# A change to a kernel

A Trainium2 kernel in raw Bass. Each change is traced through the code before it is run; then its result is given, and at the end why.

## The kernel

This version passes the check below. Parts that the changes do not touch are left out, as marked.

~~~python
import concourse.bass as bass
from concourse import mybir
from contextlib import ExitStack
# ... lines 4 to 10 stand in the diff
    TPB = S // P
    HC = H // P
    NH = 16
    D = H // NH
    E, _, GU = gate_up.shape
    I = GU // 2
    K = 8
# ... lines 18 to 30 stand in the diff
    SCALE = 1.0 / float(D) ** 0.5
    EPS = 1e-5
# ... lines 33 to 39 stand in the diff
        def sb(name, shape, dt=FP32):
            return ctx.enter_context(nc.sbuf_tensor(name, shape, dt))
        def sem(name):
            return ctx.enter_context(nc.semaphore(name))
        arena = sb("arena", [P, E * EW])
        x_sb = sb("x_sb", [P, B * TPB, H])
        gbB = sb("gbB", [P, B, H])
# ... lines 47 to 58 stand in the diff
                n = 1
                for d in shape:
                    n *= d
                w = n * (2 if dt in (BF16, FP16) else 4) // 4
                v = whole[0:parts, cur[0]:cur[0] + w]
                cur[0] += w
                assert cur[0] <= limit
                v = v if dt == FP32 else v.bitcast(dt)
                names = "abcde"[:len(shape)]
                if len(shape) == 1:
                    return v
                return v.rearrange("p (" + " ".join(names) + ") -> p " + " ".join(names), **dict(zip(names, shape)))
            return take
        ffn = region(stage, 0, stage.shape[1])
        xe = ffn([NXE, ROW])
        xeT = ffn([2, HC * CAP])
        tanhg = ffn([2, I])
        hid0 = ffn([2, I])
# ... lines 77 to 83 stand in the diff
        probT = scratch([2, 4 * SC])
        v_aug = scratch([TPB, NH, 32])
        qT = scratch([NH // 2, S], FP16)
        att_sb = scratch([2, 512])
        att_tok = scratch([TPB, H])
        attT = scratch([HC, S])
# ... lines 90 to 92 left out
        h2T = scratch([HC, S])
# ... lines 94 to 96 left out
        h1T = scratch([HC, S])
# ... lines 98 to 105 left out
        before = region(arena, EARLY * EW, EARLY * EW + 2 * 4 * SC)
        wmod_sb = before([HC, 6 * H])
        at = EARLY * EW + 2 * 4 * SC + TPB * NH * 32
        before = region(arena, at, at + NH * S // 4)
        bias_p = before([3, P], BF16, parts=4 * H // P)
        at += NH * S // 4
        before = region(arena, at, at + 8 * H)
        bias_f = before([2, P], parts=4 * H // P)
        early = region(stage, 0, stage.shape[1])
# ... lines 115 to 117 left out
        ye_ring = [ye_more[:, n, :] for n in range(5)] + kz_part[4:8] + kz_part[0:4]
        ye_ring += [rows[:, t, 0:H] for t in range(TPB)] + [zero_row[:, 0:H]]
        sent = early([2, TPB, ROW])
        sent_idx = early([2, TPB, K], U32)
        rows2 = early([TPB, ROW])
        slot_idx2 = early([TPB, K], U32)
# ... lines 124 to 128 left out
        onesb = sb("onesb", [P, P], BF16)[:, :]
# ... lines 130 to 132 left out
        condT = sb("condT", [P, 4, HC, B])
        modT = sb("modT", [P, 4, B])
        modT2 = sb("modT2", [P, 4, B])
        stats = sb("stats", [P, B * TPB, 6])
        mv1 = sb("mv1", [P, B * TPB, 2])
        neg_mean = sb("neg_mean", [P, B * TPB])
        dump = h2T
        rs1 = sb("rs1", [P, 4, B * TPB])
        mv2 = sb("mv2", [P, TPB, 2])
        rs2 = sb("rs2", [P, 4, TPB])
        rmax = sb("rmax", [P, TPB, NH])
        negr = early([TPB, NH])
        neg2 = early([TPB, P // NH, NH], BF16)
        negT = early([S], BF16)
        rden = sb("rden", [P, TPB, NH])
        logit = early([TPB, E])
        logit_rep = early([TPB, E])
        top8 = sb("top8", [P, TPB, K])
        exp8 = sb("exp8", [P, TPB, K])
        sum8 = sb("sum8", [P, TPB])
        sel = early([TPB, E], BF16)
        seen = early([TPB + 1, E], BF16)
        code = early([2, TPB, E])
        code8 = sb("code8", [P, TPB, K])
        slot_idx = sb("slot_idx", [P, TPB, K], U32)
        bank = [ctx.enter_context(nc.psum_tensor(f"bank{i}", [P, 512], FP32)) for i in range(8)]
# ... lines 159 to 173 left out
        s_fill = sem("slots_filled")
        s_zero = sem("zero_row_ready")
# ... lines 176 to 237 left out
        g_free = sem("rows_free")
        g_scat = sem("rows_scattered")
# ... lines 240 to 246 stand in the diff
        a_tg = sem("tanh_gate_ready")
        a_w = sem("gate_weight_ready")
# ... lines 249 to 252 left out
        v_ye = sem("expert_out_ready")
        s_tr = sem("token_row_loaded")
        v_pick = sem("tokens_of_slots_compared")
        v_gate = sem("own_gate_ready")
        a_high = sem("own_high_ready")
# ... lines 258 to 284 stand in the diff
            return bank[{"attT": (6, 3), "o": (7, 1), "h2T": (0, 2), "router": (7, 1)}[what][alt]]
        def probs_last(n):
            return probT[:, :, :].rearrange("p a c -> p (a c)")[:, (n % 6) * 512:(n % 6 + 1) * 512]
        def tiles(ts):
            return slice(ts[0], ts[-1] + 1)
        def own_rows(b):
            return isinstance(b, int) and b == B - 2
        def rows_of(b):
            return rows2 if own_rows(b) else rows
        def slots_of(b):
            return slot_idx2 if own_rows(b) else slot_idx
        def wait_rows_free(eng, b):
            eng.wait_ge(g_free, (1, 2, 1, 3)[b] if isinstance(b, int) else b + 1)
        r2 = rope2.rearrange("p (t h) -> p t h", t=TPB)
        def rope_part(t, n):
            return (rope1[:, t, n * H:(n + 1) * H].rearrange("p (h o d) -> p h o d", h=NH, o=1)
                    .broadcast_to([P, NH, 2, D]))
        block = ctx.enter_context(nc.Block())
        def linker(eng, chain):
            n = [0]
            def link(ins):
                n[0] += 1
                ins.then_inc(chain, 1)
                eng.wait_ge(chain, n[0])
            def clear():
                eng.sem_clear(chain)
                n[0] = 0
            return link, clear
        @block.sync
        def _(sp):
            wm = wmod.rearrange("(k p) n -> p k n", p=P)
            xr = x.rearrange("b (t p) h -> p (b t) h", p=P)
            sp.dma_start(x_sb[:, 0:TPB, :], xr[:, 0:TPB, :]).then_inc(s_x0, 16)
            sp.dma_start(condT[:, 0, :, :], cond).then_inc(s_ct, 16)
            sp.dma_start(wmod_sb[:, :, 0:2 * H], wm[:, :, 0:2 * H]).then_inc(s_m0, 16)
            sp.dma_start(bias_f[:, 0, :], bias).then_inc(s_bias, 16)
# ... lines 321 to 323 left out
            sp.dma_start(tok[:, :], token_ids).then_inc(s_rt, 16)
            sp.dma_start(x_sb[:, TPB:, :], xr[:, TPB:, :]).then_inc(s_x, 16)
# ... lines 326 to 332 left out
            def load_experts(e0, n, s):
                some = bass.ds(e0, n)
# ... lines 335 to 337 left out
                sp.dma_start(expert_w[0:I, some, HC * (GU + 1):EW],
                             down[some, :, :].rearrange("e i h -> i e h")).then_inc(s, 16)
            sp.wait_ge(s_zero, 1)
            def fill_slots(n):
                sp.dma_start(slot_rows[n * 1024:(n + 1) * 1024, :].rearrange("(e c) r -> c e r", c=CAP),
                             zero_row[:, None, :].broadcast_to([P, 8, ROW])).then_inc(s_fill, 16)
# ... lines 344 to 347 left out
            sp.wait_ge(s_md, 16)
            sp.dma_start(gaB, mod_dram[None, :, H:2 * H].broadcast_to([P, B, H])).then_inc(s_mb, 16)
# ... lines 350 to 361 stand in the diff
            load_experts(EARLY, AFTER_PV, s_lw[1])
            sp.wait_ge(p_o, B + 1)
            load_experts(EARLY + AFTER_PV, AFTER_O - AFTER_PV, s_lw[2])
# ... lines 365 to 393 stand in the diff
            sp.wait_ge(s_out, 16 * B)
        @block.gpsimd
        def _(pool):
            link, clear = linker(pool, gch)
            last_slot = nc.gpsimd.to_reg(SLOTS - 1)
# ... lines 399 to 402 left out
            link(nc.gpsimd.tensor_copy(bias_p[:, 1, :], bias_f[:, 1, :]))
            link(nc.gpsimd.tensor_tensor(bias_f[:, 0, :], bias_f[:, 1, :], bias_p[:, 1, :], ALU.subtract))
# ... lines 405 to 415 stand in the diff
            pool.wait_ge(v_xn, 1)
            nc.gpsimd.memset(kz[:, :, :].bitcast(FP32), 0.0)
            pool.wait_ge(s_c, 16)
            nc.gpsimd.tensor_copy(ident16, ident)
# ... lines 420 to 422 left out
            nc.gpsimd.tensor_copy(identb, ident)
# ... lines 424 to 426 left out
            nc.gpsimd.tensor_copy(pickb[:, :, :], cst[:, 4 * P:4 * P + NH, None].broadcast_to([P, NH, P])).then_inc(g_csts, 1)
            pool.wait_ge(s_w2, 32)
            def router_columns(e0, e1):
                for k in range(HC):
                    c = k * (GU + 1) + GU
# ... lines 432 to 438 stand in the diff
                    pool.wait_ge(v_neg, B + 1)
                elif n in (2, 3, 4, 5, 6, 7, 8, 9):
# ... lines 441 to 476 left out
            def scatter(b):
                src, idx = rows_of(b), slots_of(b)
# ... lines 479 to 486 left out
                for t in range(TPB):
# ... lines 488 to 490 left out
                    for k in range(K):
                        if b < B - 2:
                            beside(b, K * t + k)
                        elif b == B - 2:
                            beside_last_attention(K * t + k)
                        pool.indirect_dma_start(
                            slot_rows, bass.IndirectOffsetOnAxis(ap=idx[:, t, k:k + 1], axis=0),
                            src[:, t, :], None, bounds_check=last_slot,
                            oob_is_err=False).then_inc(g_last[k] if (b, t) == (B - 1, TPB - 1) else g_scat, 16)
                        if b < B - 2 and (t, k) == (0, 0):
                            fresh_rows((1, B - 1)[b]).then_inc(g_free, 1)
# ... lines 502 to 519 stand in the diff
            act.wait_ge(s_ct, 16)
            nc.scalar.activation(condT[:, 1, :, :], condT[:, 0, :, :], ACT.Tanh, scale=0.5).then_inc(a_tanh, 1)
# ... lines 522 to 528 left out
            def front(it):
                act.wait_ge(p_xnT, it + 1)
                for k in range(HC):
                    nc.scalar.activation(h1T[:, k, :], bank[3][:, k * S:(k + 1) * S], ACT.Identity,
                                         bias=modT[:, k, bass.ts(it, 1)], scale=modT[:, 2 + k, bass.ts(it, 1)]).then_inc(a_h1T, 1)
# ... lines 534 to 537 left out
            def softmax(b, it):
                n = 0
                for g in range(4):
                    if g >= 2:
                        act.wait_ge(p_pv, 4 * b + g - 1)
                    for part in range(3):
                        act.wait_ge(p_s2, 12 * b + n + 1)
                        dst = probT[:, g % 2, part * 512:(part + 1) * 512]
                        nc.scalar.activation(dst, bank[4 + n % 3][:, :], ACT.Exp, scale=SCALE).then_inc(a_exp, 1)
# ... lines 547 to 576 left out
            def h2_copy(b, ts, n, alt):
                act.wait_ge(p_h2T, n)
                q = slice(ts[0] * P, (ts[-1] + 1) * P)
                for k in range(HC):
                    src = back_bank("h2T", alt)[:, k * S:(k + 1) * S]
                    nc.scalar.activation(h2T[:, k, q], src[:, q], ACT.Identity, bias=modT2[:, k, bass.ds(b, 1)],
                                         scale=modT2[:, HC + k, bass.ds(b, 1)]).then_inc(a_h2T, 1)
            def rows_copy(b, ts, n, alt):
# ... lines 585 to 587 left out
                nc.scalar.activation(rows_of(b)[:, tiles(ts), 0:H], src[:, tiles(ts), :], ACT.Copy).then_inc(a_rows, 1)
# ... lines 589 to 593 left out
            def negs(it):
                act.wait_ge(p_negT, it + 1)
                nc.scalar.activation(negT, bankb[0][:, 0:S], ACT.Copy).then_inc(a_negT, 1)
            def statistics(n0, n1):
# ... lines 598 to 601 left out
                for n in range(n0, n1):
                    last = nc.scalar.activation(dump[:, n % TPB, :], x_sb[:, n, :], ACT.Square, scale=1.0 / float(H) ** 0.5,
                                                bias=neg_mean[:, n:n + 1], accum_out=mv1[:, n, 1:2])
# ... lines 605 to 662 left out
            with act.Fori(1, B - 1) as it:
                clear()
                one_round(it, True)
            clear()
# ... lines 667 to 682 left out
            h2_normalise(B - 1, (1,), B + 1)
            h2_copy(B - 1, (1,), B + 1, 1)
# ... lines 685 to 691 stand in the diff
                    if not (first and j < 2):
                        act.wait_ge(p_gu, s - 1)
                    nc.scalar.activation(xeT[:, j % 2, :], bank[j % 2][:, 0:HC * CAP], ACT.Copy).then_inc(a_xeT, 1)
# ... lines 695 to 708 stand in the diff
                    if not (first and j < 4):
                        act.wait_ge(p_ye, s - 3)
                    nc.scalar.activation(hidT[:, q % 2, :], bank[4 + q % 2][0:I, 0:CAP], ACT.Copy).then_inc(a_hidT, 1)
            for j in range(GRP):
                expert_steps(0, j, True, False)
            with act.Fori(1, E // GRP - 1) as i:
                for j in range(GRP):
                    expert_steps(i, j, False, False)
            def high_of_own(e):
                n, q = e - ADDED, e % GRP
                act.wait_ge(p_ye, e + 1)
                act.wait_ge(v_gate, n + 1)
                nc.scalar.activation(own_high[:, n, :], bank[6 + q % 2][:, 0:H], ACT.Copy,
                                     scale=own_gate[:, n:n + 1]).then_inc(a_high, 1)
            def mid_of_own(e):
                n = e - ADDED
                act.wait_ge(v_ye, e + 1)
# ... lines 726 to 732 stand in the diff
                    mid_of_own(s - 4)
        @block.tensor
        def _(pe):
            mm = nc.tensor.matmul
            def keep_warm(n, idle=bank[0]):
                for _ in range(n):
                    mm(idle[:, :], onesb, onesb[:, None, :].broadcast_to([P, 4, P]), start=True, stop=True)
# ... lines 740 to 757 left out
            def mod_transpose():
                pe.wait_ge(v_mod, 1)
                nc.tensor.transpose(bank[7][0:B * 2 * HC, P:2 * P], gates.rearrange("p b n -> p (b n)"),
                                    ident).then_inc(p_modR, 1)
# ... lines 762 to 770 left out
            def qkv(it, t, what=(0, 1)):
                pe.wait_ge(a_h1T, HC * (it + 1))
                for n in what:
                    dst, c0, c1 = ((bank[1 + t][:, :], 0, 2 * H), (bank[3][:, t * H:(t + 1) * H], 2 * H, 3 * H))[n]
# ... lines 775 to 778 left out
                    mm(dst, ones3, bias3[:, c0:c1], start=False, stop=True).then_inc((p_qkv, p_v)[n], 1)
# ... lines 780 to 864 left out
            def o_proj(ts, n, alt):
                pe.wait_ge(a_attT, n)
                for t in ts:
                    dst = back_bank("o", alt)[:, t * H:(t + 1) * H]
# ... lines 869 to 892 left out
            def ranks(ts, n, alt):
                pe.wait_ge(v_sel, n)
                for t in ts:
                    dst = back_bank("router", alt)[:, 256 + t * E:256 + (t + 1) * E]
# ... lines 897 to 1048 left out
            pe.wait_ge(v_slot, TPB * B)
            keep_warm(30, bank[4])
            pe.wait_ge(g_scat, 16 * K * (B * TPB - 1))
# ... lines 1052 to 1066 stand in the diff
                    pe.wait_ge(a_xeT, s)
                    if not (first and j < 3):
                        pe.wait_ge(v_hid, s - 2)
                        pe.wait_ge(a_w, s - 2)
                    for k in range(HC):
                        last = mm(bank[2 + q % 2][:, 0:GU + 1], xeT[:, q % 2, k * CAP:(k + 1) * CAP],
                                  expert_w[:, s - 1, k * (GU + 1):(k + 1) * (GU + 1)], start=k == 0, stop=k == HC - 1)
                    last.then_inc(p_gu, 1)
                if not (first and j < 2) and not (last_ and j > 1):
                    q = (j - 2) % GRP
                    pe.wait_ge(v_hid, s - 1)
                    if not (first and j < 4):
                        pe.wait_ge(a_hidT, s - 3)
                    nc.tensor.transpose(bank[4 + q % 2][0:I, 0:CAP], hid[:, q % 2, :], ident).then_inc(p_hidT, 1)
                if not (first and j < 3):
                    q = (j - 3) % GRP
                    pe.wait_ge(a_hidT, s - 2)
                    if not (first and j < 5):
                        pe.wait_ge(v_ye, s - 4)
                    mm(bank[6 + q % 2][:, 0:H], hidT[:, q % 2, :], expert_w[0:I, s - 3, HC * (GU + 1):EW],
                       start=True, stop=True).then_inc(p_ye, 1)
            for j in range(GRP):
                expert_steps(0, j, True, False)
            with pe.Fori(1, EARLY // GRP) as i:
                for j in range(GRP):
                    expert_steps(i, j, False, False)
# ... lines 1093 to 1101 stand in the diff
            pe.wait_ge(a_xeT, E)
            pe.wait_ge(v_hid, E)
            for b in range(B):
                for t in range(TPB):
                    dst = bank[b][:, t * H:(t + 1) * H]
                    of = b * S + t * P
                    for n in range(NPICK):
                        if (b, t) == (0, 0):
                            pe.wait_ge(v_low, n + 1)
                        for y in (own_high, own_mid, own_low):
                            last = mm(dst, picked[:, n, of:of + P], y[:, n, :], start=n == 0 and y is own_high,
                                      stop=n == NPICK - 1 and y is own_low)
                last.then_inc(p_late, 1)
        @block.vector
        def _(dve):
            link, clear = linker(dve, vch)
            V = nc.vector
            V.memset(onesb, 1.0).then_inc(v_ones, 1)
            dve.wait_ge(a_tanh, 1)
            link(V.scalar_tensor_tensor(condT[:, 2, :, :], condT[:, 1, :, :], 1.0, condT[:, 0, :, :], ALU.add, ALU.mult))
            V.tensor_scalar(condT[:, 3, :, :], condT[:, 2, :, :], 0.5, None, ALU.mult).then_inc(v_silu, 1)
            def statistics(n0, n1):
                for n in range(n0, n1):
                    link(V.bn_stats(stats[:, n, :], x_sb[:, n, :]))
                for n in range(n0, n1):
                    link(V.bn_aggr(mv1[:, n, :], stats[:, n, :]))
                V.tensor_scalar(rs1[:, 0, n0:n1], mv1[:, n0:n1, 1], EPS, None, ALU.add).then_inc(v_var1, 1)
            def refine(rs):
                link(V.scalar_tensor_tensor(rs[:, 1, :], rs[:, 2, :], -0.5, rs[:, 2, :], ALU.mult, ALU.mult))
                link(V.tensor_tensor(rs[:, 1, :], rs[:, 1, :], rs[:, 0, :], ALU.mult))
# ... lines 1132 to 1136 left out
            def modulation_front():
# ... lines 1138 to 1140 left out
                V.tensor_scalar(modT[:, 2:4, :], modv[:, 2:4, :], 1.0, None, ALU.add).then_inc(v_modT, 1)
            def modulation_columns():
# ... lines 1143 to 1151 left out
                V.scalar_tensor_tensor(g, mod_t[:, 1, :, :], 0.25, mod_t[:, 0, :, :], ALU.max,
                                       ALU.mult).then_inc(v_mod, 1)
# ... lines 1154 to 1162 left out
            def rope_tile(it, t):
# ... lines 1164 to 1175 left out
                V.tensor_tensor(rope1[:, t, :], rope1[:, t, :], rope2, ALU.add).then_inc(v_rope, 1)
# ... lines 1177 to 1186 left out
            def maxima(it, n0, n1):
                for n in range(n0, n1):
# ... lines 1189 to 1194 left out
                    V.tensor_reduce(rmax[:, qt, h0:h0 + 2 * nh - 1:2], src, AX.X, ALU.max).then_inc(v_max, 1)
# ... lines 1196 to 1201 left out
            def attention_out(b, ts, banks):
                for t in ts:
# ... lines 1204 to 1206 left out
                    dst = att_tok[:, t, :].rearrange("p (m par d) -> p par m d", par=2, d=D)
                    V.tensor_tensor(dst, src[:, :, 0:D].rearrange("p (par m) d -> p par m d", par=2),
                                    rden[:, t, :].rearrange("p (par m o) -> p par m o", par=2, o=1).broadcast_to([P, 2, NH // 2, D]),
                                    ALU.mult).then_inc(v_att, 1)
            def residual(b, ts, n, alt):
# ... lines 1212 to 1214 left out
                xb = x_sb[:, bass.ds(TPB * b + ts[0], len(ts)), :]
                link(V.tensor_tensor(r2[:, for_all, :], back_bank("o", alt)[:, :].rearrange("p (t h) -> p t h", t=TPB)[:, for_all, :],
                                     mrow(b, ts), ALU.mult))
                link(V.tensor_tensor(xb, xb, r2[:, for_all, :], ALU.add))
                for t in ts:
                    link(V.bn_stats(stats[:, t, :], x_sb[:, TPB * b + t, :]))
                for t in ts:
                    link(V.bn_aggr(mv2[:, t, :], stats[:, t, :]))
                V.tensor_scalar(rs2[:, 0, for_all], mv2[:, for_all, 1], EPS, None, ALU.add).then_inc(v_x2, 1)
            def finish_rstd(ts, n):
# ... lines 1225 to 1227 left out
                V.scalar_tensor_tensor(rs2[:, 1, a], mv2[:, a, 0], -1.0, rs2[:, 3, a], ALU.mult, ALU.mult).then_inc(v_nm, 1)
            def picks(b, ts, n, alt):
# ... lines 1230 to 1240 left out
                last = V.tensor_tensor(sel[:, a, :], lg[:, a, :], logit_rep[:, a, :], ALU.not_equal)
                if len(ts) == TPB:
                    link(last)
                    last = V.tensor_tensor(seen[:, 1, :], seen[:, 0, :], sel[:, 0, :], ALU.add)
# ... lines 1245 to 1250 stand in the diff
                link(V.tensor_tensor(code[:, 1, a, :], sel[:, a, :], base, ALU.mult))
            def slots(b, ts, n, alt):
                a = tiles(ts)
                dve.wait_ge(a_sum, TPB * b + ts[-1] + 1)
                link(V.reciprocal(rows_of(b)[:, a, H + 1], sum8[:, a]))
                dve.wait_ge(p_cum, n)
                rank = back_bank("router", alt)[:, 256:256 + TPB * E].rearrange("p (t e) -> p t e", t=TPB)[:, a, :]
                link(V.scalar_tensor_tensor(code[:, 0, a, :], rank, -1.0, code[:, 1, a, :], ALU.mult, ALU.add))
                V.scalar_tensor_tensor(code[:, 0, a, :], rank, float(CAP), code[:, 0, a, :], ALU.is_le, ALU.mult).then_inc(v_rank, 1)
                dve.wait_ge(v_rank, n + 1)
                if len(ts) == TPB:
                    link(V.tensor_tensor(seen[:, 0, :], seen[:, TPB - 1, :], sel[:, TPB - 1, :], ALU.add))
                for t in ts:
                    link(V.max(code8[:, t, :], code[:, 0, t, :]))
                for t in ts:
                    V.tensor_scalar(slots_of(b)[:, t, :], code8[:, t, :], -1.0, float(BIGSLOT), ALU.mult, ALU.add).then_inc(v_slot, 1)
# ... lines 1267 to 1269 left out
            plain_link, plain_clear = link, clear
            def link(ins):
                chain_count[0] += 1
                plain_link(ins)
            def clear():
                chain_count[0] = 0
                plain_clear()
            def mrow(b, ts):
                return gaB[:, bass.ts(b, 1), :].broadcast_to([P, len(ts), H])
# ... lines 1279 to 1299 left out
            V.tensor_scalar(rs1[:, 0, 2 * TPB:], mv1[:, 2 * TPB:, 1], EPS, None, ALU.add).then_inc(v_var1, 1)
# ... lines 1301 to 1333 left out
            with dve.Fori(1, B - 1) as it:
                clear()
                one_round(it, True)
            clear()
            one_round(B - 1, False)
            clear()
# ... lines 1340 to 1347 left out
            picks(B - 1, (1,), B + 1, 1)
            slots(B - 1, (1,), B + 1, 1)
# ... lines 1350 to 1359 stand in the diff
                    dve.wait_ge(a_w, s)
                    if not (first and j < 3):
                        dve.wait_ge(p_hidT, s - 2)
                    link(V.scalar_tensor_tensor(hid0[:, q % 2, :], tanhg[:, q % 2, :], 1.0, gu[:, 0:I], ALU.add, ALU.mult))
                    V.scalar_tensor_tensor(hid[:, q % 2, :], hid0[:, q % 2, :], 0.5, gu[:, I:GU],
                                           ALU.mult, ALU.mult).then_inc(v_hid, 1)
                if not (first and j < 3) and not own:
                    q = (j - 3) % GRP
# ... lines 1368 to 1389 stand in the diff
                V.scalar_tensor_tensor(own_ye[:, n, :], bank[6 + q % 2][:, 0:H], own_gate[:, n:n + 1], own_high[:, n, :],
                                       ALU.mult, ALU.subtract).then_inc(v_ye, 1)
            def rest_of_mid(e):
# ... lines 1393 to 1410 stand in the diff
                if s < E + 3:
                    expert_steps(s)
                if ADDED <= s - 1 < E:
                    gate_of_own(s - 1)
                if ADDED <= s - 3 < E:
                    rest_of_high(s - 3)
                if ADDED <= s - 4 < E:
# ... lines 1418 to 1435 stand in the diff
    from concourse.bass_utils import run_bass_kernel_spmd
    a = {n.removeprefix("L0_"): np.asarray(v) for n, v in inputs.items()}
    f32 = np.float32
    B, S, H = a["attn_x"].shape
    D, P, E, CAP = 16, 128, a["ffn_router_weight"].shape[0], 128
    half = D // 2
    inv = (1.0 / np.float32(10000.0) ** (np.arange(half, dtype=f32) / f32(half))).astype(f32)
    ang = np.arange(S, dtype=f32)[:, None] * inv[None, :]
    cos = np.repeat(np.cos(ang), 2, axis=-1)
    sin = np.repeat(np.sin(ang), 2, axis=-1)
    sin[:, 0::2] *= -1
    rope = np.stack([cos, sin], 1).astype(f32)
    r = np.arange(P)
    consts = np.concatenate([
        np.eye(P),
        np.where(r[None, :] <= r[:, None], 0.0, -1e30),
        np.where(r[None, :] >= r[:, None], 0.0, -1e30),
        r[:, None] <= r[None, :],
# ... lines 1454 to 1460 stand in the diff
        "bias": np.concatenate([a["attn_bq"], a["attn_bk"], a["attn_bv"], a["attn_bo"]]).reshape(-1, P),
        "woT": np.ascontiguousarray(a["attn_Wo"].T),
        "routerT": np.ascontiguousarray(a["ffn_router_weight"].T),
        "gate_up": a["ffn_gate_up_proj"],
        "down": a["ffn_down_proj"],
        "cond": np.ascontiguousarray(a["c"].T.reshape(H // P, P, B).transpose(1, 0, 2)),
        "wmod": a["wmod"],
        "rope": rope,
        "consts": consts,
        "token_ids": token_ids,
        "token_row": np.arange(B * S).astype(np.float16)[None, :],
    }
    nc = bacc.Bacc("TRN2", target_bir_lowering=False, num_devices=1)
    args = [nc.dram_tensor(f"in_{n}", v.shape, mybir.dt.from_np(v.dtype), kind="ExternalInput").ap()
            for n, v in arrays.items()]
    args.append(nc.dram_tensor("out_y", (B, S, H), mybir.dt.float32, kind="ExternalOutput").ap())
    adaln_moe_program(nc, *args)
    got = run_bass_kernel_spmd(nc, [{f"in_{n}": v for n, v in arrays.items()}], core_ids=[0])
    return got.results[0]["out_y"]
~~~

## The check

Each version is built for the chip and then run in the instruction-level simulator with its race detector on. The run must end, and the outputs must be finite and agree with the reference within bounds. A version can fail by a data race, a semaphore race, a deadlock, NaN or inf, wrong values, a read of memory that it has not written, or a refusal by the build. The simulator fills memory that was never written with NaN and refuses most reads of bytes that still belong to an earlier tile. The race detector takes semaphore waits and drains, with what follows from them, as order. Queue order serves between TensorE's matmuls and transposes, except in the row-tile case below; on another engine it does not order a compute instruction's write after an earlier compute instruction's read, whatever the distance. It also counts as data races, when nothing orders them, two engines on one PSUM bank and 32-partition quadrant, reads included; two matmuls from different row tiles of one tiling mode into one bank and quadrant; and two Pool instructions in which different Q7 cores both read or both write the same 16 partitions, the cores being counted from each operand's start partition. A wait on an engine's compute instruction covers its earlier compute instructions. Most reads of SBUF or PSUM bytes last written under another tensor's name are refused, padding included.

## Change 1, to the kernel above

~~~diff
--- before.py
+++ after.py
@@ -4,7 +4,7 @@
 def adaln_moe_program(nc, x, wqkvT, bias, woT, routerT, gate_up, down, cond, wmod,
                       rope, consts, token_ids, token_row, out):
     FP32, BF16, FP16 = mybir.dt.float32, mybir.dt.bfloat16, mybir.dt.float16
-    I32, U32 = mybir.dt.int32, mybir.dt.uint32
+    I32, U32, I8 = mybir.dt.int32, mybir.dt.uint32, mybir.dt.int8
     ACT, ALU, AX = mybir.ActivationFunctionType, mybir.AluOpType, mybir.AxisListType
     B, S, H = x.shape
     P = 128
@@ -18,13 +18,13 @@
     CAP = 128
     TOK = B * S
     SLOTS = E * CAP
-    ROW = H + 4
-    NACC = 3
+    ROW = H + 4 + E // 4
     RING = 16
-    NPICK = 9
+    NPICK = 6
     AFTER_O = 11
     ADDED = E - NPICK
-    ACCROWS = TOK + CAP
+    READY = ADDED - K
+    LATE = E - 8
     EW = HC * (GU + 1) + H
     EARLY = 32
     GRP = 8
@@ -33,7 +33,7 @@
     FAR = -3.0e38
     BIGSLOT = 2 * SLOTS
     slot_rows = nc.dram_tensor("slot_rows", [SLOTS, ROW], FP32, kind="Internal").ap()
-    sums = [nc.dram_tensor(f"sum{a}", [ACCROWS, H], FP32, kind="Internal").ap() for a in range(NACC)]
+    planes = nc.dram_tensor("planes", [K * TOK, H], FP32, kind="Internal").ap()
     mod_dram = nc.dram_tensor("mod_rows", [B, 2 * H], FP32, kind="Internal").ap()
     ctx = ExitStack()
     with ctx:
@@ -47,12 +47,12 @@
         rows = sb("rows", [P, TPB, ROW])
         cst = sb("cst", [P, 4 * P + NH + E])
         ident = cst[:, 0:P]
-        tok = sb("tok", [P, B * TPB + 1], I32)
+        tok = sb("tok", [P, B * TPB + 1])
         router_sb = sb("router_sb", [P, HC, E])
         zero_row = sb("zero_row", [P, ROW])
         expert_w = arena[:, :].rearrange("p (e w) -> p e w", w=EW)
         NXE = 8
-        stage = sb("stage", [P, NXE * (ROW + 5) + 2 * HC * CAP + 6 * I + 2 * CAP + 224 + 5 * H])
+        stage = sb("stage", [P, NXE * (ROW + 1) + 2 * HC * CAP + 6 * I + 2 * CAP + 64 + 5 * H])
         def region(whole, at, limit):
             cur = [at]
             def take(shape, dt=FP32, parts=P):
@@ -77,7 +77,7 @@
         hid = ffn([2, I])
         hidT = ffn([2, CAP], parts=I)
         gatew = ffn([NXE])
-        meta = ffn([4, E])
+        where = ffn([E], U32)
         ye_more = ffn([5, H])
         SC = TPB * S - P
         scratch = region(arena, EARLY * EW, E * EW)
@@ -240,7 +240,9 @@
         g_last = [sem(f"last_tile_scattered{k}") for k in range(K)]
         g_rcol = sem("router_columns")
         xe_ld = [sem(f"slot_rows_loaded{j}") for j in range(NXE)]
-        v_meta = sem("meta_copied")
+        v_where = sem("places_ready")
+        late_ld = [sem(f"late_slot_rows_loaded{j}") for j in range(NXE)]
+        s_fillp = sem("planes_filled")
         p_xeT = sem("xeT_in_bank")
         a_xeT = sem("xeT_ready")
         p_gu = sem("gate_up_in_bank")
@@ -258,27 +260,32 @@
         a_mid = sem("own_mid_ready")
         v_low = sem("own_low_ready")
         p_late = sem("late_outputs_in_banks")
-        added = [sem(f"added{a}") for a in range(NACC)]
-        sum_ld = [[sem(f"sums_loaded{a}_{b}") for b in range(B)] for a in range(NACC)]
+        moved = [sem(f"moved_from_buffer{r}") for r in range(RING)]
+        plane_ld = [sem(f"plane_loaded{k}") for k in range(K - 1)]
+        last_ld = [sem(f"last_plane_loaded{b}") for b in range(B)]
+        g_fold = sem("gpsimd_folded")
         v_out = sem("out_ready")
         s_out = sem("out_stored")
         groups = [[par + 8 * half + 2 * i for i in range(4)] for par in range(2) for half in range(2)]
-        part = arena[:, 0:NACC * B * TPB * H].rearrange("p (a b t h) -> p a b t h", a=NACC, b=B, t=TPB)
-        late = region(arena, NACC * B * TPB * H, EARLY * EW)
+        part = arena[:, 0:K * B * TPB * H].rearrange("p (k n h) -> p k n h", k=K, h=H)
+        late = region(arena, K * B * TPB * H, 41 * EW)
+        xe_late = late([NXE, ROW])
         token_sb = late([TOK], FP16)
         picked = late([NPICK, TOK], BF16)
-        token_f = late([NPICK])
         own_ye = late([NPICK, H])
         own_gate = late([NPICK])
         own_high = late([NPICK, H], BF16)
         own_mid = late([NPICK, H], BF16)
         own_low = late([NPICK, H], BF16)
-        def sum_of(e):
-            return e % NACC
-        fold_order = sorted(range(NACC), key=lambda a: max(e for e in range(ADDED) if sum_of(e) == a))
-        whole = fold_order[0]
-        def adds_before(e, a):
-            return sum(1 for n in range(e) if sum_of(n) == a)
+        def rows_in(e):
+            return xe_late[:, e - LATE, :] if e >= LATE else xe[:, e % NXE, :]
+        def wait_rows_in(eng, e):
+            if e >= LATE:
+                eng.wait_ge(late_ld[e - LATE], 16)
+            else:
+                eng.wait_ge(xe_ld[e % NXE], 16 * (e // NXE) + 16)
+        def uses(e):
+            return e // RING + 1
         ALL = range(TPB)
         chunks = [(g, 0, 4, 0) for g in range(4)] + [(g, i0, 2, 1) for g in range(4) for i0 in (0, 2)]
         def back_bank(what, alt):
@@ -350,12 +357,12 @@
             sp.dma_start(gbB[:, :, :], mod_dram[None, :, 0:H].broadcast_to([P, B, H])).then_inc(s_mb, 16)
             for n in range(2, 8):
                 fill_slots(n)
-            for a in range(NACC):
-                sp.dma_start(sums[a].rearrange("(n p) h -> p n h", p=P),
-                             zero_row[:, None, 0:H].broadcast_to([P, ACCROWS // P, H])).then_inc(s_fill, 16)
             for e0 in range(0, EARLY, GRP):
                 load_experts(e0, GRP, s_ew)
             load_experts(EARLY + ANYTIME, E - EARLY - ANYTIME, s_ew)
+            for k in range(K):
+                sp.dma_start(planes[k * TOK:(k + 1) * TOK, :].rearrange("(n p) h -> p n h", p=P),
+                             zero_row[:, None, 0:H].broadcast_to([P, TOK // P, H])).then_inc(s_fillp, 16)
             sp.wait_ge(p_qkT, 4 * B)
             load_experts(EARLY + AFTER_QK, ANYTIME - AFTER_QK, s_lw[0])
             sp.wait_ge(p_pv, 4 * B + 4)
@@ -365,29 +372,35 @@
             sp.wait_ge(v_slot, B * TPB)
             load_experts(EARLY + AFTER_O, AFTER_QK - AFTER_O, s_lw[3])
             sp.wait_ge(g_scat, 16 * K * (B * TPB - 1))
+            slots_by_expert = slot_rows.rearrange("(e c) r -> c e r", c=CAP)
             def load_slots(i, j, first):
                 e = GRP * i + j
                 if not first:
-                    sp.wait_ge(v_meta, e - GRP + 1)
-                    sp.wait_ge(p_xeT, e - GRP + 1)
-                sp.dma_start(xe[:, j, :], slot_rows.rearrange("(e c) r -> c e r", c=CAP)[:, e, :]).then_inc(xe_ld[j], 16)
+                    sp.wait_ge(v_ye, e - GRP + 1)
+                sp.dma_start(xe[:, j, :], slots_by_expert[:, e, :]).then_inc(xe_ld[j], 16)
             for j in range(GRP):
                 sp.wait_ge(g_last[j], 16)
                 load_slots(0, j, True)
             def load_eight(i):
                 for j in range(GRP):
                     load_slots(i, j, False)
-            with sp.Fori(1, 6) as i:
+            with sp.Fori(1, LATE // GRP) as i:
                 load_eight(i)
+            for j in range(NXE):
+                sp.dma_start(xe_late[:, j, :], slots_by_expert[:, LATE + j, :]).then_inc(late_ld[j], 16)
             sp.dma_start(token_sb, token_row.broadcast_to([P, TOK])).then_inc(s_tr, 16)
-            with sp.Fori(6, E // GRP) as i:
-                load_eight(i)
-            for a in fold_order:
-                sp.wait_ge(added[a], 16 * adds_before(ADDED, a))
-                for b in range(B):
-                    sp.dma_start(part[:, a, b, :, :],
-                                 sums[a][b * S:(b + 1) * S, :].rearrange("(t p) h -> p t h", p=P)
-                                 ).then_inc(sum_ld[a][b], 16)
+            for e in range(READY - RING + 1, READY):
+                sp.wait_ge(moved[e % RING], 16 * uses(e))
+            for k in range(K):
+                e = READY + k
+                sp.wait_ge(moved[e % RING], 16 * uses(e))
+                plane = planes[k * TOK:(k + 1) * TOK, :].rearrange("(n p) h -> p n h", p=P)
+                if k < K - 1:
+                    sp.dma_start(part[:, k, :, :], plane).then_inc(plane_ld[k], 16)
+                else:
+                    for b in range(B):
+                        ts = slice(TPB * b, TPB * b + TPB)
+                        sp.dma_start(part[:, k, ts, :], plane[:, ts, :]).then_inc(last_ld[b], 16)
             for b in range(B):
                 sp.wait_ge(v_out, b + 1)
                 sp.dma_start(out[b].rearrange("(t p) h -> p t h", p=P), x_sb[:, bass.ts(b, TPB), :]).then_inc(s_out, 16)
@@ -405,11 +418,11 @@
             nc.gpsimd.tensor_copy(bias_p[:, 2, :], bias_f[:, 0, :]).then_inc(g_bias, 1)
             link(nc.gpsimd.memset(zero_row[:, :], 0.0))
             pool.wait_ge(s_rt, 32)
-            nc.gpsimd.tensor_copy(zero_row[:, H + 2:H + 3].bitcast(I32), tok[:, B * TPB:B * TPB + 1]).then_inc(s_zero, 1)
+            nc.gpsimd.tensor_copy(zero_row[:, H + 2:H + 3], tok[:, B * TPB:B * TPB + 1]).then_inc(s_zero, 1)
             def fresh_rows(b):
                 r = rows_of(b)
                 nc.gpsimd.memset(r[:, :, H + 3:H + 4], 0.0)
-                return nc.gpsimd.tensor_copy(r[:, :, H + 2:H + 3].bitcast(I32),
+                return nc.gpsimd.tensor_copy(r[:, :, H + 2:H + 3],
                                              tok[:, TPB * b:TPB * (b + 1)].rearrange("p (t o) -> p t o", o=1))
             fresh_rows(B - 2)
             fresh_rows(0).then_inc(g_free, 1)
@@ -432,7 +445,7 @@
                     nc.gpsimd.tensor_copy(expert_w[:, e0:e1, c:c + 1],
                                           router_sb[:, k, e0:e1].rearrange("p (e o) -> p e o", o=1)).then_inc(g_rcol, 1)
             router_columns(0, EARLY)
-            pool.wait_ge(s_fill, 16 * (8 + NACC))
+            pool.wait_ge(s_fill, 16 * 8)
             def beside_last_attention(n):
                 c = B - 1
                 if n == 1:
@@ -502,18 +515,25 @@
             for b in range(B):
                 scatter(b)
             router_columns(EARLY, E)
-            def add_expert(e):
-                a = sum_of(e)
+            pool.wait_ge(s_fillp, 16 * K)
+            def move_expert(e):
                 pool.wait_ge(v_ye, e + 1)
-                where = bass.IndirectOffsetOnAxis(ap=meta[:, 2, e:e + 1].bitcast(U32), axis=0)
-                if adds_before(e, a):
-                    pool.wait_ge(added[a], 16 * adds_before(e, a))
-                    pool.indirect_dma_start(sums[a], where, ye_ring[e % RING], None,
-                                            compute_op=ALU.add).then_inc(added[a], 16)
-                else:
-                    pool.indirect_dma_start(sums[a], where, ye_ring[e % RING], None).then_inc(added[a], 16)
+                pool.indirect_dma_start(planes, bass.IndirectOffsetOnAxis(ap=where[:, e:e + 1], axis=0),
+                                        ye_ring[e % RING], None, bounds_check=last_slot,
+                                        oob_is_err=False).then_inc(moved[e % RING], 16)
             for e in range(ADDED):
-                add_expert(e)
+                move_expert(e)
+            clear()
+            pool.wait_ge(plane_ld[0], 16)
+            pool.wait_ge(plane_ld[1], 16)
+            link(nc.gpsimd.tensor_tensor(part[:, 0, :, :], part[:, 0, :, :], part[:, 1, :, :], ALU.add))
+            pool.wait_ge(plane_ld[2], 16)
+            link(nc.gpsimd.tensor_tensor(part[:, 0, :, :], part[:, 0, :, :], part[:, 2, :, :], ALU.add))
+            for b in range(B):
+                ts = slice(TPB * b, TPB * b + TPB)
+                link(nc.gpsimd.tensor_tensor(part[:, 0, ts, :], part[:, 0, ts, :],
+                                             gbB[:, b:b + 1, :].broadcast_to([P, TPB, H]), ALU.mult))
+            nc.gpsimd.tensor_tensor(part[:, 0, :, :], part[:, 0, :, :], x_sb[:, :, :], ALU.add).then_inc(g_fold, 1)
         @block.scalar
         def _(act):
             link, clear = linker(act, ach)
@@ -685,7 +705,7 @@
             rows_copy(B - 1, (1,), B + 1, 1)
             exp_sums(B - 1, (1,), B + 1)
             nc.scalar.preload_act_table_set("exp_and_others")
-            def expert_steps(i, j, first, last):
+            def expert_steps(i, j, first, last, unrolled=False):
                 s = GRP * i + j
                 if not last:
                     act.wait_ge(p_xeT, s + 1)
@@ -695,14 +715,13 @@
                 if not (first and j < 1) and not (last and j > 0):
                     q = (j - 1) % GRP
                     act.wait_ge(p_gu, s)
-                    act.wait_ge(v_meta, s)
                     if not (first and j < 3):
                         act.wait_ge(v_hid, s - 2)
                     nc.scalar.activation(tanhg[:, q % 2, :], bank[2 + q % 2][:, 0:I], ACT.Tanh, scale=0.5).then_inc(a_tg, 1)
                     if not first:
                         act.wait_ge(v_ye, s - GRP + (j == 0))
                     nc.scalar.activation(gatew[:, q:q + 1], bank[2 + q % 2][:, GU:GU + 1], ACT.Exp,
-                                         bias=meta[:, 0, bass.ds(s - 1, 1)]).then_inc(a_w, 1)
+                                         bias=(rows_in(s - 1) if unrolled else xe[:, q, :])[:, H:H + 1]).then_inc(a_w, 1)
                 if not (first and j < 2) and not (last and j > 1):
                     q = (j - 2) % GRP
                     act.wait_ge(p_hidT, s - 1)
@@ -726,7 +745,7 @@
                 nc.scalar.activation(own_mid[:, n, :], own_ye[:, n, :], ACT.Copy).then_inc(a_mid, 1)
             for s in range(E - GRP, E + 4):
                 if s < E + 3:
-                    expert_steps(s // GRP, s % GRP, False, s >= E)
+                    expert_steps(s // GRP, s % GRP, False, s >= E, True)
                 if ADDED <= s - 3 < E:
                     high_of_own(s - 3)
                 if ADDED <= s - 4 < E:
@@ -1052,15 +1071,19 @@
             keep_warm(3, bank[4])
             pe.wait_ge(g_rcol, HC)
             pe.wait_ge(s_ew, 16 * 3 * (EARLY // GRP + 1))
-            def expert_steps(i, j, first, last_):
+            def expert_steps(i, j, first, last_, unrolled=False):
                 s = GRP * i + j
                 if not last_:
-                    pe.wait_ge(xe_ld[j], 16 * i + 16)
+                    if unrolled:
+                        wait_rows_in(pe, s)
+                    else:
+                        pe.wait_ge(xe_ld[j], 16 * i + 16)
+                    x_rows = rows_in(s) if unrolled else xe[:, j, :]
                     if not (first and j < 2):
                         pe.wait_ge(a_xeT, s - 1)
                     for k in range(HC):
                         dst = bank[j % 2][:, k * CAP:(k + 1) * CAP]
-                        last = nc.tensor.transpose(dst, xe[:, j, k * P:(k + 1) * P], ident)
+                        last = nc.tensor.transpose(dst, x_rows[:, k * P:(k + 1) * P], ident)
                     last.then_inc(p_xeT, 1)
                 if not (first and j < 1) and not (last_ and j > 0):
                     q = (j - 1) % GRP
@@ -1093,9 +1116,11 @@
             pe.wait_ge(g_rcol, 2 * HC)
             for n in range(4):
                 pe.wait_ge(s_lw[n], 16 * 3)
-            with pe.Fori(EARLY // GRP, E // GRP) as i:
+            with pe.Fori(EARLY // GRP, LATE // GRP) as i:
                 for j in range(GRP):
                     expert_steps(i, j, False, False)
+            for j in range(GRP):
+                expert_steps(LATE // GRP, j, False, False, True)
             for j in range(3):
                 expert_steps(E // GRP, j, False, True)
             pe.wait_ge(v_pick, NPICK)
@@ -1245,6 +1270,9 @@
                 last.then_inc(v_sel, 1)
                 V.tensor_scalar(rows_of(b)[:, a, H:H + 1], top8[:, a, 0:1], -1.0, None, ALU.mult).then_inc(v_top, 1)
                 dve.wait_ge(v_sel, n)
+                for t in ts:
+                    link(V.tensor_tensor_scan(rows_of(b)[:, t, H + 4:ROW].bitcast(I8), onesb[:, 0:E], sel[:, t, :],
+                                              -1.0, ALU.mult, ALU.add))
                 if ts == (0,):
                     link(V.tensor_tensor(seen[:, 1, :], seen[:, 0, :], sel[:, 0, :], ALU.add))
                 base = cst[:, None, 4 * P + NH:4 * P + NH + E].broadcast_to([P, len(ts), E])
@@ -1350,10 +1378,11 @@
             def expert_steps(s):
                 j, first, last_ = s % GRP, s < GRP, s >= E
                 own = s - 3 >= ADDED
-                if not last_:
-                    dve.wait_ge(xe_ld[j], 16 * (s // GRP) + 16)
-                    V.tensor_copy(meta[:, 0:3, s:s + 1],
-                                  xe[:, j, H:H + 3].rearrange("p (c o) -> p c o", o=1)).then_inc(v_meta, 1)
+                if s < ADDED:
+                    wait_rows_in(dve, s)
+                    got = rows_in(s)
+                    V.scalar_tensor_tensor(where[:, s:s + 1], got[:, H + 4:ROW].bitcast(I8)[:, s:s + 1], float(TOK),
+                                           got[:, H + 2:H + 3], ALU.mult, ALU.add).then_inc(v_where, 1)
                 if not (first and j < 1) and not (last_ and j > 0):
                     q = (j - 1) % GRP
                     gu = bank[2 + q % 2]
@@ -1368,22 +1397,20 @@
                     dve.wait_ge(p_ye, s - 2)
                     dve.wait_ge(a_w, s - 2)
                     if s - 3 >= RING:
-                        a = sum_of(s - 3 - RING)
-                        dve.wait_ge(added[a], 16 * adds_before(s - 3 - RING + 1, a))
+                        dve.wait_ge(moved[(s - 3) % RING], 16 * uses(s - 3 - RING))
                     V.tensor_scalar(ye_ring[(s - 3) % RING], bank[6 + q % 2][:, 0:H], gatew[:, q:q + 1],
-                                    meta[:, 1, s - 3:s - 2],
+                                    rows_in(s - 3)[:, H + 1:H + 2],
                                     ALU.mult, ALU.mult).then_inc(v_ye, 1)
             def pick_tokens(e):
-                n, j = e - ADDED, e % GRP
-                dve.wait_ge(xe_ld[j], 16 * (e // GRP) + 16)
+                n = e - ADDED
+                wait_rows_in(dve, e)
                 if n == 0:
                     dve.wait_ge(s_tr, 16)
-                link(V.tensor_copy(token_f[:, n:n + 1], xe[:, j, H + 2:H + 3].bitcast(I32)))
-                V.tensor_scalar(picked[:, n, :], token_sb, token_f[:, n:n + 1], None, ALU.is_equal).then_inc(v_pick, 1)
+                V.tensor_scalar(picked[:, n, :], token_sb, rows_in(e)[:, H + 2:H + 3], None, ALU.is_equal).then_inc(v_pick, 1)
             def gate_of_own(e):
                 n, q = e - ADDED, e % GRP
                 dve.wait_ge(a_w, e + 1)
-                V.tensor_tensor(own_gate[:, n:n + 1], gatew[:, q:q + 1], meta[:, 1, e:e + 1], ALU.mult).then_inc(v_gate, 1)
+                V.tensor_tensor(own_gate[:, n:n + 1], gatew[:, q:q + 1], rows_in(e)[:, H + 1:H + 2], ALU.mult).then_inc(v_gate, 1)
             def rest_of_high(e):
                 n, q = e - ADDED, e % GRP
                 dve.wait_ge(a_high, n + 1)
@@ -1393,18 +1420,12 @@
                 n = e - ADDED
                 dve.wait_ge(a_mid, n + 1)
                 V.tensor_tensor(own_low[:, n, :], own_ye[:, n, :], own_mid[:, n, :], ALU.subtract).then_inc(v_low, 1)
-            def add_sum(b, a):
-                dve.wait_ge(sum_ld[a][b], 16)
-                return V.tensor_tensor(part[:, whole, b, :, :], part[:, whole, b, :, :], part[:, a, b, :, :], ALU.add)
-            def add_late(b):
-                dve.wait_ge(p_late, b + 1)
-                return V.tensor_tensor(part[:, whole, b, :, :], part[:, whole, b, :, :],
-                                       bank[b][:, :].rearrange("p (t h) -> p t h", t=TPB), ALU.add)
-            def gated(b):
-                s0 = part[:, whole, b, :, :]
+            def fold(k):
+                dve.wait_ge(plane_ld[k], 16)
+                return V.tensor_tensor(part[:, 3, :, :], part[:, 3, :, :], part[:, k, :, :], ALU.add)
+            def gated(k, b):
                 ts = slice(TPB * b, TPB * b + TPB)
-                link(V.tensor_tensor(s0, s0, gbB[:, b:b + 1, :].broadcast_to([P, TPB, H]), ALU.mult))
-                return V.tensor_tensor(x_sb[:, ts, :], x_sb[:, ts, :], s0, ALU.add)
+                return V.tensor_tensor(part[:, k, ts, :], part[:, k, ts, :], gbB[:, b:b + 1, :].broadcast_to([P, TPB, H]), ALU.mult)
             for s in range(E + 4):
                 if s < E and s % RING == 0:
                     clear()
@@ -1418,18 +1439,22 @@
                     rest_of_mid(s - 4)
                 if ADDED <= s + 5 < E:
                     pick_tokens(s + 5)
+            dve.wait_ge(plane_ld[3], 16)
+            for k in range(4, K - 1):
+                link(fold(k))
             for b in range(B):
-                dve.wait_ge(sum_ld[whole][b], 16)
-                if b < 2:
-                    link(add_late(b))
-            for a in fold_order[1:-1]:
-                for b in range(B):
-                    link(add_sum(b, a))
+                ts = slice(TPB * b, TPB * b + TPB)
+                dve.wait_ge(p_late, b + 1)
+                link(V.tensor_tensor(part[:, 3, ts, :], part[:, 3, ts, :],
+                                     bank[b][:, :].rearrange("p (t h) -> p t h", t=TPB), ALU.add))
+                link(gated(3, b))
+            dve.wait_ge(g_fold, 1)
+            link(V.tensor_tensor(part[:, 3, :, :], part[:, 3, :, :], part[:, 0, :, :], ALU.add))
             for b in range(B):
-                link(add_sum(b, fold_order[-1]))
-                if b >= 2:
-                    link(add_late(b))
-                gated(b).then_inc(v_out, 1)
+                ts = slice(TPB * b, TPB * b + TPB)
+                dve.wait_ge(last_ld[b], 16)
+                link(gated(K - 1, b))
+                V.tensor_tensor(x_sb[:, ts, :], part[:, 3, ts, :], part[:, K - 1, ts, :], ALU.add).then_inc(v_out, 1)
 def kernel(**inputs):
     import numpy as np
     import concourse.bacc as bacc
@@ -1454,7 +1479,8 @@
         (r[:, None] % 16 == np.arange(16)[None, :]) & (r[:, None] < 32),
         np.broadcast_to(2 * E * CAP + 1 - CAP * np.arange(E), (P, E)),
     ], 1).astype(f32)
-    token_ids = (r[:, None] + P * np.arange(B * S // P + 1)[None, :]).astype(np.int32)
+    token_ids = (r[:, None] + P * np.arange(B * S // P + 1)[None, :]).astype(f32)
+    token_ids[:, -1] = 16 * B * S
     arrays = {
         "x": a["attn_x"],
         "wqkvT": np.ascontiguousarray(np.concatenate([a["attn_Wq"], a["attn_Wk"], a["attn_Wv"]], 0).T),
~~~

### Trace

Step 1. The hunks in order.
- Constants: I8 added, `ROW = H + 4 + E // 4`, `NPICK = 6`, READY, LATE; NACC and ACCROWS go.
- DRAM: three `sums` become `planes` of `[K * TOK, H]`. `tok` becomes float.
- Stage: resized, `meta` replaced by `where`.
- Semaphores: `v_meta`, `added` and `sum_ld` go; `v_where`, `late_ld`, `s_fillp`, `moved`, `plane_ld`, `last_ld` and `g_fold` come.
- Arena: `part` holds K planes, `late` runs to `41 * EW` and holds `xe_late`; helpers `rows_in`, `wait_rows_in` and `uses` are new.
- Sync: plane fills after the expert loads, slots 56 to 63 into `xe_late`, plane loads.
- Pool: float row tags, the fill wait cut to `16 * 8`, plain scatters, three folds.
- Scalar and TensorE: unrolled last group reading `xe_late`.
- Vector: the rank scan, `where`, ring waits on `moved`, the new final fold. Host: float ids, last column `16 * B * S`.

Step 2. Sizes. `fill_slots` covers 8 × 1024 rows, so SLOTS = 8192, E = 64 and CAP = 128. Two H columns fill a 512-word bank, so H = 256; with TPB = 2, S = 256. `bank[b]` and the `(1, 2, 1, 3)[b]` waits fit B = 4, so TOK = 1024. Then K * TOK = 8192, ROW = 276, ADDED = 58, READY = 50, LATE = 56.

Step 3. Space. `ffn` takes 8·276 + 512 + 6I + 256 + 8 + 64 + 1280 words. The stage formula gives 8·277 + 512 + 6I + 256 + 64 + 1280, the same. Against the old version, stage loses 64 words, `rows` gains 32 and `zero_row` gains 16, so the total falls. `part` takes 16384 words and `late` needs 2208 + 512 + 3072 + 1536 + 6 + 2304 = 9638. The value of I is not printed, so the arena and early-region asserts cannot be totalled.

Step 4. Does `xe_late` overwrite weights in use? It is issued behind the load for e = 47, which waits `v_ye` ≥ 40, so experts 0 to 39 are finished. `xe_late` ends at word 18592, below `EARLY * EW` for any EW above 581, which the old `late` region comes close to requiring. `picked` is first written at s = 53, after `p_ye` ≥ 51; that covers every expert below 41. Closed by those two waits.

Step 5. Index arithmetic. The scan starts at -1.0 and adds `sel`, giving the token's 0-based rank of expert e among its chosen experts in ascending order, from -1 to 7. This fits int8. `where` = rank·1024 + token. An empty slot carries rank byte 0 and id 16384, above `last_slot` = 8191, and is skipped by `bounds_check`. The id 16384 equals no value in `token_sb`, so `picked` is zero there. Each (rank, token) pair is unique, so scatters name distinct rows. The values are sound.

Step 6. Ring waits. For e = 16, `moved[0]` ≥ 16·uses(0) = 16; for e = 57, `moved[9]` ≥ 16·uses(41) = 48, the third use (9, 25, 41). Each semaphore has one DMA in flight, since the next move on it needs the `v_ye` that follows this wait. Closed.

Step 7. Who else reads ring slots? `ye_ring` has 5 + 4 + 4 + 2 entries before `zero_row[:, 0:H]`, so slot 15 is `zero_row`. The plane fills read `zero_row[:, None, 0:H]` and signal `s_fillp`. Formerly the pool waited `16 * (8 + NACC)` before any scatter, which reached Vector through `g_scat` and `xe_ld`. That wait is now `16 * 8`, and `s_fillp` is awaited only by the pool before `move_expert(0)`.
Vector writes slot 15 for e = 15 at s = 18. It waits `p_ye`, `a_w` and nothing on `moved`, because s - 3 = 15 is below RING. The slot loads behind `p_ye` wait `v_ye` and `g_last`, neither of which follows `s_fillp`. The later `s_lw` loads share the Sync queue, but the Trainium skill on DMA says two DMAs through one queue are not ordered and only the full completion semaphore orders them. So Vector's write to `zero_row` is unordered with the fill's read. That is a race on every schedule by order, although the fills probably finish early in time.

Step 8. Plane loads. Sync waits for the moves of experts 35 to 49, then for plane k waits only `moved[(50 + k) % 16]`. Ring slots also cover e = 34 and earlier: e = 50 shares slot 2 with 34 and 18, so everything up to expert 50 + k has landed. Is plane k then final?
Rank k can be held by any expert from k up to 56 + k, since 7 - k chosen experts must follow. The moved ones run to 57. Plane 0 would need expert 56, and planes 1 to 7 need expert 57.
- Plane 7 waits e = 57. Closed.
- Plane 6 waits e = 56. A token choosing expert 57 and exactly one of 58 to 63 gives expert 57 rank 6, so move 57 writes row 6·1024 + token of `planes`.
- Plane 5 waits e = 55; experts 56 and 57 can hold rank 5.

Step 9. How common is it? Expert 57 is chosen by roughly 128 of 1024 tokens under even routing, and a sizeable share of those have exactly one choice among 58 to 63. Dozens of rows of plane 6 are therefore written by move 57. The load `part[:, 6, :, :]` is issued once move 56 has landed, with nothing from move 57 awaited before it. DRAM bytes are read while an unordered scatter writes them. If the read wins, those contributions are lost, which would also make wrong values.

Step 10. Remaining places. Pool folds planes 0 to 2 after three `plane_ld` waits and chained links; all operands are SBUF float32. Vector folds 3 to 6 and takes the banks after `p_late`; `g_fold` orders part 0. `gatew` reuse keeps its `v_ye` wait, and `where` reaches the pool through the later `v_ye` on Vector, with `v_where` never awaited. The buffer reload waits `v_ye` of e - 8, which follows `p_xeT`, `a_w` and the `where` read. `xe` slots 2 to 7 of group 6 stay in place for experts 50 to 55. No fault there.

Step 11. Weighing. Two unordered pairs stand: Vector's e = 15 write over `zero_row` against the plane fills, met first, and the scatters of late experts against plane loads 0 to 6. Both lack any wait, so a race report is the expected first failure. Wrong sums would follow only if the detector passed both.

Verdict before the run: it fails with a data race (chance of passing: 4 in 100).

### Result

The version produced NaN or inf.

~~~text
NonfiniteError: rows has 306 nan elements, 0.4330842391304348%
~~~

## Trying a fix

The message counts 306 NaN in 0.4330842391304348% of `rows`, hence 70656 elements, which is 128 · 2 · 276 with the new `ROW`. The `tensor_tensor_scan` starts at `-1.0` and writes int8, so each expert before a token's first choice gets byte 0xFF. Four such bytes in one word are a float32 NaN; with 8 choices among 64 that gives about 1.2 words per token, near 306 for 256 tokens. The scatter moves `rows` as FP32. This repair keeps these words finite: ranks counted from 0, chosen ones 1 to 8, with the extra `TOK` taken off both host token rows, so `where` and `picked` still match. The row format stays. Steps 8 and 9 also show plane loads issued before their last scatters; plane 0 needs move 56 and the others need move 57, so those waits are mended too.

~~~diff
--- before.py
+++ after.py
@@ -24,5 +24,5 @@
     AFTER_O = 11
     ADDED = E - NPICK
-    READY = ADDED - K
+    READY = ADDED - 2
     LATE = E - 8
     EW = HC * (GU + 1) + H
@@ -393,5 +393,5 @@
                 sp.wait_ge(moved[e % RING], 16 * uses(e))
             for k in range(K):
-                e = READY + k
+                e = min(READY + k, ADDED - 1)
                 sp.wait_ge(moved[e % RING], 16 * uses(e))
                 plane = planes[k * TOK:(k + 1) * TOK, :].rearrange("(n p) h -> p n h", p=P)
@@ -1273,5 +1273,5 @@
                 for t in ts:
                     link(V.tensor_tensor_scan(rows_of(b)[:, t, H + 4:ROW].bitcast(I8), onesb[:, 0:E], sel[:, t, :],
-                                              -1.0, ALU.mult, ALU.add))
+                                              0.0, ALU.mult, ALU.add))
                 if ts == (0,):
                     link(V.tensor_tensor(seen[:, 1, :], seen[:, 0, :], sel[:, 0, :], ALU.add))
@@ -1480,5 +1480,5 @@
         np.broadcast_to(2 * E * CAP + 1 - CAP * np.arange(E), (P, E)),
     ], 1).astype(f32)
-    token_ids = (r[:, None] + P * np.arange(B * S // P + 1)[None, :]).astype(f32)
+    token_ids = (r[:, None] + P * np.arange(B * S // P + 1)[None, :] - B * S).astype(f32)
     token_ids[:, -1] = 16 * B * S
     arrays = {
@@ -1495,5 +1495,5 @@
         "consts": consts,
         "token_ids": token_ids,
-        "token_row": np.arange(B * S).astype(np.float16)[None, :],
+        "token_row": np.arange(-B * S, 0).astype(np.float16)[None, :],
     }
     nc = bacc.Bacc("TRN2", target_bir_lowering=False, num_devices=1)
~~~

Rank bytes now run from 0 to 8, so no word is NaN. Tags from -1024 to -1 are exact in float16, and `where` gives 0 to 8191 for chosen rows and 16384 for empty slots. The plane waits name only issued moves, and none of those moves depends on a plane load, so no deadlock follows. The plane fills' reads of `zero_row` precede the slot loads' writes on the same rings. A left-out use of the token tags or another hidden race remains the risk. Chance of passing: 77 in 100.

The patched version passed the check.

The run confirms that the patch passes (not run on a chip). It cures the NaN words by changing the bytes and leaves the format alone. The new plane waits name the moves that step 8's bound requires, no more. They give up most of the staggered start: plane 0 waits for move 56 and the other planes all wait for move 57. No run tested that hunk alone, so its need rests on the code, not on a message.

## Why change 1 failed

The rule comes from the message: the checker refuses most float reads of non-finite data, whatever the bytes are meant to be. The first float read of those words is the pool's `tensor_copy` of `src[:, :, :]` into `sent`; the message names only `rows`. Before the change no packed bytes stood there, as `ROW` ended at `H + 4`. On a chip the NaN itself looks harmless, since the printed code moves these words without a cast and uses them only through `bitcast(I8)` (not run).

The trace in hindsight. Step 5 went wrong. It found ranks "from -1 to 7", wrote "This fits int8" and closed with "The values are sound". It checked the bytes as integers and never as the FP32 words that `rows` holds and the scatter moves. Both were printed: the `.bitcast(I8)` target inside an FP32 tile, and the start `-1.0`. Step 11 then ranked two races first, although the first scatters of such rows come before any plane load or ring write.

Steps 8 and 9 found a second fault that the code supports: moves 56 and 57 can write planes loaded earlier. The failing run did not report it, and the patched version mends it together with the first, so no run shows it alone.

Step 7's pair on `zero_row` is untouched by the patch, and the patched version passed. Its "race on every schedule" was therefore false. Vector has no printed wait on `s_fillp`, but the pair is the fill's read against a later write, and step 7 took only half of what the Trainium skill on DMA says: in one engine's queue, a later descriptor's completion does guarantee that an earlier one has finished reading, though not writing. The `xe` loads follow the fills on the Sync queue, both span 128 partitions and so all 16 engines, and Vector's write follows the full `xe_ld` counts.

Step 4 also named the wrong load. `LATE // GRP` is 7, so the loop before the `xe_late` loads ends with e = 55 and its wait is `v_ye` ≥ 48, not the load for e = 47 with `v_ye` ≥ 40. The true wait is the stronger one, so the step's conclusion holds.

To carry over. When a change packs small integers into a float tile through a bitcast, work out the float words that the stored values form, negative ones above all, and look for every read of the tile as float, DMA included. Four int8 bytes of -1 are an FP32 NaN.
